# Plain edge stage: source of the column numbers for the one-hot build in the unfiltered pass

A Trainium2 kernel in raw Bass, reviewed for correctness before it was run.

## The reference

~~~python
import numpy as np
import jax
import jax.numpy as jnp
def _softmax(x, axis=-1):
    return jax.nn.softmax(x, axis=axis)
def _gelu(x):
    return jax.nn.gelu(x, approximate=True)
def _silu(x):
    return jax.nn.silu(x)
def _sigmoid(x):
    return jax.nn.sigmoid(x)
def _layernorm(x, axis=-1, eps=1e-05):
    m = jnp.mean(x, axis=axis, keepdims=True)
    v = jnp.var(x, axis=axis, keepdims=True)
    return (x - m) / jnp.sqrt(v + eps)
def _scatter_add(tgt, idx, src, axis=0):
    return tgt.at[idx].add(src)
def _segment_sum(src, seg, n):
    return jax.ops.segment_sum(src, seg, n)
kernel_name = 'mk_gnn_preln_d4_gnn_r16_561742'
def setup_inputs(seed: int=0):
    np.random.seed(seed)
    _w = jnp.asarray
    def _rec_inputs():
        import jax
        import jax.numpy as jnp
        _gk = jax.random.key(seed)
        x = -0.0003713 + 1 * jax.random.normal(jax.random.fold_in(_gk, 1), (6250, 256), jnp.float32)
        src = jax.random.randint(jax.random.fold_in(_gk, 2), (100000,), 0, 6250, jnp.int32)
        dst = jax.random.randint(jax.random.fold_in(_gk, 3), (100000,), 0, 6250, jnp.int32)
        _o = jnp.argsort(dst, stable=True)
        src = src[_o]
        dst = dst[_o]
        edge_attr_128 = -5.16925e-05 + 1.00005 * jax.random.normal(jax.random.fold_in(_gk, 11), (100000, 128), jnp.float32)
        edge_attr_32 = -5.25733e-05 + 1.00007 * jax.random.normal(jax.random.fold_in(_gk, 12), (100000, 32), jnp.float32)
        edge_weight = jax.random.uniform(jax.random.fold_in(_gk, 14), (100000,), jnp.float32, 0.0, 0.999998)
        return (x, src, dst, edge_attr_128, edge_attr_32, edge_weight)
    x, src, dst, edge_attr_128, edge_attr_32, edge_weight = _rec_inputs()
    def _L0_gnn_setup():
        import jax, jax.numpy as jnp
        import numpy as np
        N_NODES = 3125
        N_EDGES = 50000
        D_MODEL = 256
        NUM_HEADS = 8
        HEAD_DIM = D_MODEL // NUM_HEADS
        D_FF = 2 * D_MODEL
        NEG_SLOPE = 0.2
        BN_EPS = 1e-05
        def _batch_norm(h, g, b):
            mean = jnp.mean(h, axis=0)
            var = jnp.mean((h - mean) ** 2, axis=0)
            return (h - mean) * jax.lax.rsqrt(var + BN_EPS) * g + b
        key = jax.random.key(seed)
        ks = jax.random.split(key, 16)
        x = jax.random.normal(ks[0], (N_NODES, D_MODEL), dtype=jnp.float32)
        src = jax.random.randint(ks[1], (N_EDGES,), 0, N_NODES)
        off = jax.random.randint(ks[2], (N_EDGES,), 1, N_NODES)
        dst = (src + off) % N_NODES
        edge_index = jnp.stack([src, dst]).astype(jnp.int64)
        def lin(k, fi, fo):
            s = 1.0 / np.sqrt(fi)
            return jax.random.uniform(k, (fi, fo), jnp.float32, -s, s)
        inp = {'x': x, 'edge_index': edge_index, 'Wq': lin(ks[3], D_MODEL, D_MODEL), 'bq': jnp.zeros((D_MODEL,), jnp.float32), 'Wk': lin(ks[4], D_MODEL, D_MODEL), 'bk': jnp.zeros((D_MODEL,), jnp.float32), 'Wv': lin(ks[5], D_MODEL, D_MODEL), 'bv': jnp.zeros((D_MODEL,), jnp.float32), 'Wo': lin(ks[6], D_MODEL, D_MODEL), 'bo': jnp.zeros((D_MODEL,), jnp.float32), 'W1': lin(ks[7], D_MODEL, D_FF), 'b1': jnp.zeros((D_FF,), jnp.float32), 'W2': lin(ks[8], D_FF, D_MODEL), 'b2': jnp.zeros((D_MODEL,), jnp.float32), 'bn1_g': jnp.ones((D_MODEL,), jnp.float32), 'bn1_b': jnp.zeros((D_MODEL,), jnp.float32), 'bn2_g': jnp.ones((D_MODEL,), jnp.float32), 'bn2_b': jnp.zeros((D_MODEL,), jnp.float32)}
        return inp
    _L0_gnn_all = _L0_gnn_setup()
    _L0_gnn_in = {k: v for k, v in _L0_gnn_all.items() if k in ('Wq', 'bq', 'Wk', 'bk', 'Wv', 'bv', 'Wo', 'bo', 'W1', 'b1', 'W2', 'b2', 'bn1_g', 'bn1_b', 'bn2_g', 'bn2_b')}
    del _L0_gnn_all
    def _L1_gnn_setup():
        import jax, jax.numpy as jnp
        import numpy as np
        PI = float(np.pi)
        CUTOFF = 5.0
        N_NODES, N_EDGES = (3125, 31250)
        HIDDEN, FILTERS, RADIAL = (256, 128, 32)
        key = jax.random.key(seed)
        ks = jax.random.split(key, 12)
        inv = lambda f: 1.0 / np.sqrt(f)
        return {'x': jax.random.normal(ks[0], (N_NODES, HIDDEN), jnp.float32), 'rbf': jax.random.normal(ks[1], (N_EDGES, RADIAL), jnp.float32), 'dists': jax.random.uniform(ks[2], (N_EDGES,), jnp.float32), 'edge_index': jax.random.randint(ks[3], (2, N_EDGES), 0, N_NODES, jnp.int64), 'W_n2m': jax.random.uniform(ks[4], (FILTERS, HIDDEN), jnp.float32, -inv(HIDDEN), inv(HIDDEN)), 'b_n2m': jnp.zeros((FILTERS,), jnp.float32), 'W_r2m': jax.random.uniform(ks[5], (FILTERS, RADIAL), jnp.float32, -inv(RADIAL), inv(RADIAL)), 'b_r2m': jnp.zeros((FILTERS,), jnp.float32), 'W_lin1': jax.random.uniform(ks[6], (FILTERS, FILTERS), jnp.float32, -inv(FILTERS), inv(FILTERS)), 'W_lin2': jax.random.uniform(ks[7], (FILTERS, FILTERS), jnp.float32, -inv(FILTERS), inv(FILTERS)), 'b_lin2': jnp.zeros((FILTERS,), jnp.float32), 'W_m2n': jax.random.uniform(ks[8], (HIDDEN, FILTERS), jnp.float32, -inv(FILTERS), inv(FILTERS))}
    _L1_gnn_all = _L1_gnn_setup()
    _L1_gnn_in = {k: v for k, v in _L1_gnn_all.items() if k in ('W_n2m', 'b_n2m', 'W_r2m', 'b_r2m', 'W_lin1', 'W_lin2', 'b_lin2', 'W_m2n')}
    del _L1_gnn_all
    def _L2_gnn_setup():
        import jax, jax.numpy as jnp
        import numpy as np
        N_NODES = 3125
        N_EDGES = 50000
        IN_DIM = 256
        OUT_DIM = 256
        HEADS = 1
        EDGE_DIM = 128
        NEG_SLOPE = 0.01
        key = jax.random.key(seed)
        ks = jax.random.split(key, 8)
        x = jax.random.normal(ks[0], (N_NODES, IN_DIM), dtype=jnp.float32)
        edge_index = jax.random.randint(ks[1], (2, N_EDGES), 0, N_NODES, dtype=jnp.int64)
        edge_attr = jax.random.normal(ks[2], (N_EDGES, EDGE_DIM), dtype=jnp.float32)
        hc = HEADS * OUT_DIM
        Wn = jax.random.normal(ks[3], (hc, IN_DIM), dtype=jnp.float32) / np.sqrt(IN_DIM)
        bn = jnp.zeros((hc,), dtype=jnp.float32)
        We = jax.random.normal(ks[4], (hc, EDGE_DIM), dtype=jnp.float32) / np.sqrt(EDGE_DIM)
        be = jnp.zeros((hc,), dtype=jnp.float32)
        attn = jax.random.normal(ks[5], (1, HEADS, OUT_DIM), dtype=jnp.float32) * np.sqrt(2.0 / (HEADS * OUT_DIM + 1))
        return {'x': x, 'edge_index': edge_index, 'edge_attr': edge_attr, 'Wn': Wn, 'bn': bn, 'We': We, 'be': be, 'attn': attn}
    _L2_gnn_all = _L2_gnn_setup()
    _L2_gnn_in = {k: v for k, v in _L2_gnn_all.items() if k in ('Wn', 'bn', 'We', 'be', 'attn')}
    del _L2_gnn_all
    def _L3_gnn_setup():
        import jax, jax.numpy as jnp
        import numpy as np
        N_NODES = 3125
        N_EDGES = 50000
        D_IN = 256
        D_OUT = 256
        key = jax.random.key(seed)
        k1, k2, k3 = jax.random.split(key, 3)
        x = jax.random.normal(k1, (N_NODES, D_IN), dtype=jnp.float32)
        edge_index = jax.random.randint(k2, (2, N_EDGES), 0, N_NODES, dtype=jnp.int64)
        W = jax.random.normal(k3, (D_IN, D_OUT), dtype=jnp.float32) * (1.0 / np.sqrt(D_IN))
        b = jnp.zeros((D_OUT,), dtype=jnp.float32)
        return {'x': x, 'edge_index': edge_index, 'W': W, 'b': b}
    _L3_gnn_all = _L3_gnn_setup()
    _L3_gnn_in = {k: v for k, v in _L3_gnn_all.items() if k in ('W', 'b')}
    del _L3_gnn_all
    return {'x': x, 'src': src, 'dst': dst, 'edge_attr_128': edge_attr_128, 'edge_attr_32': edge_attr_32, 'edge_weight': edge_weight, 'L0_gnn_Wq': _L0_gnn_in['Wq'], 'L0_gnn_bq': _L0_gnn_in['bq'], 'L0_gnn_Wk': _L0_gnn_in['Wk'], 'L0_gnn_bk': _L0_gnn_in['bk'], 'L0_gnn_Wv': _L0_gnn_in['Wv'], 'L0_gnn_bv': _L0_gnn_in['bv'], 'L0_gnn_Wo': _L0_gnn_in['Wo'], 'L0_gnn_bo': _L0_gnn_in['bo'], 'L0_gnn_W1': _L0_gnn_in['W1'], 'L0_gnn_b1': _L0_gnn_in['b1'], 'L0_gnn_W2': _L0_gnn_in['W2'], 'L0_gnn_b2': _L0_gnn_in['b2'], 'L0_gnn_bn1_g': _L0_gnn_in['bn1_g'], 'L0_gnn_bn1_b': _L0_gnn_in['bn1_b'], 'L0_gnn_bn2_g': _L0_gnn_in['bn2_g'], 'L0_gnn_bn2_b': _L0_gnn_in['bn2_b'], 'L1_gnn_W_n2m': _L1_gnn_in['W_n2m'], 'L1_gnn_b_n2m': _L1_gnn_in['b_n2m'], 'L1_gnn_W_r2m': _L1_gnn_in['W_r2m'], 'L1_gnn_b_r2m': _L1_gnn_in['b_r2m'], 'L1_gnn_W_lin1': _L1_gnn_in['W_lin1'], 'L1_gnn_W_lin2': _L1_gnn_in['W_lin2'], 'L1_gnn_b_lin2': _L1_gnn_in['b_lin2'], 'L1_gnn_W_m2n': _L1_gnn_in['W_m2n'], 'L2_gnn_Wn': _L2_gnn_in['Wn'], 'L2_gnn_bn': _L2_gnn_in['bn'], 'L2_gnn_We': _L2_gnn_in['We'], 'L2_gnn_be': _L2_gnn_in['be'], 'L2_gnn_attn': _L2_gnn_in['attn'], 'L3_gnn_W': _L3_gnn_in['W'], 'L3_gnn_b': _L3_gnn_in['b']}
def reference(x, src, dst, edge_attr_128, edge_attr_32, edge_weight, L0_gnn_Wq, L0_gnn_bq, L0_gnn_Wk, L0_gnn_bk, L0_gnn_Wv, L0_gnn_bv, L0_gnn_Wo, L0_gnn_bo, L0_gnn_W1, L0_gnn_b1, L0_gnn_W2, L0_gnn_b2, L0_gnn_bn1_g, L0_gnn_bn1_b, L0_gnn_bn2_g, L0_gnn_bn2_b, L1_gnn_W_n2m, L1_gnn_b_n2m, L1_gnn_W_r2m, L1_gnn_b_r2m, L1_gnn_W_lin1, L1_gnn_W_lin2, L1_gnn_b_lin2, L1_gnn_W_m2n, L2_gnn_Wn, L2_gnn_bn, L2_gnn_We, L2_gnn_be, L2_gnn_attn, L3_gnn_W, L3_gnn_b):
    import jax
    import jax.numpy as jnp
    def _L0_gnn_ref(x, edge_index, Wq, bq, Wk, bk, Wv, bv, Wo, bo, W1, b1, W2, b2, bn1_g, bn1_b, bn2_g, bn2_b):
        import jax, jax.numpy as jnp
        import numpy as np
        N_NODES = 3125
        N_EDGES = 50000
        D_MODEL = 256
        NUM_HEADS = 8
        HEAD_DIM = D_MODEL // NUM_HEADS
        D_FF = 2 * D_MODEL
        NEG_SLOPE = 0.2
        BN_EPS = 1e-05
        def _batch_norm(h, g, b):
            mean = jnp.mean(h, axis=0)
            var = jnp.mean((h - mean) ** 2, axis=0)
            return (h - mean) * jax.lax.rsqrt(var + BN_EPS) * g + b
        N = x.shape[0]
        Qh = (x @ Wq + bq).reshape(N, NUM_HEADS, HEAD_DIM)
        Kh = (x @ Wk + bk).reshape(N, NUM_HEADS, HEAD_DIM)
        Vh = (x @ Wv + bv).reshape(N, NUM_HEADS, HEAD_DIM)
        s = jnp.einsum('nhc,nhc->nh', Qh, Kh) / jnp.sqrt(jnp.float32(HEAD_DIM))
        loops = jnp.arange(N, dtype=edge_index.dtype)
        src = jnp.concatenate([edge_index[0], loops])
        dst = jnp.concatenate([edge_index[1], loops])
        alpha = jax.nn.leaky_relu(s[src] + s[dst], NEG_SLOPE)
        m = jax.ops.segment_max(alpha, dst, num_segments=N)
        e = jnp.exp(alpha - m[dst])
        denom = jax.ops.segment_sum(e, dst, num_segments=N)
        a = e / denom[dst]
        msg = Vh[src] * a[:, :, None]
        attn = jax.ops.segment_sum(msg, dst, num_segments=N).reshape(N, D_MODEL)
        h = attn @ Wo + bo
        h = x + h
        h = _batch_norm(h, bn1_g, bn1_b)
        h2 = jax.nn.relu(h @ W1 + b1) @ W2 + b2
        h = _batch_norm(h + h2, bn2_g, bn2_b)
        return h
    def _L1_gnn_ref(x, rbf, dists, edge_index, W_n2m, b_n2m, W_r2m, b_r2m, W_lin1, W_lin2, b_lin2, W_m2n):
        import jax, jax.numpy as jnp
        import numpy as np
        PI = float(np.pi)
        CUTOFF = 5.0
        N_NODES, N_EDGES = (3125, 31250)
        HIDDEN, FILTERS, RADIAL = (256, 128, 32)
        edge_attr = rbf @ W_r2m.T + b_r2m
        h = x @ W_n2m.T + b_n2m
        C = 0.5 * (jnp.cos(dists * (PI / CUTOFF)) + 1.0)
        W = edge_attr * C[:, None]
        h = h @ W_lin1.T
        msg = h[edge_index[0]] * W
        agg = jax.ops.segment_sum(msg, edge_index[1], num_segments=x.shape[0])
        h = agg @ W_lin2.T + b_lin2
        return h @ W_m2n.T
    def _L2_gnn_ref(x, edge_index, edge_attr, Wn, bn, We, be, attn):
        import jax, jax.numpy as jnp
        import numpy as np
        N_NODES = 3125
        N_EDGES = 50000
        IN_DIM = 256
        OUT_DIM = 256
        HEADS = 1
        EDGE_DIM = 128
        NEG_SLOPE = 0.01
        N = x.shape[0]
        H, C = (attn.shape[1], attn.shape[2])
        src, dst = (edge_index[0], edge_index[1])
        h = x @ Wn.T + bn
        e = edge_attr @ We.T + be
        xj = h[src].reshape(-1, H, C)
        ee = e.reshape(-1, H, C)
        a = jax.nn.leaky_relu(jnp.sum((xj + ee) * attn, axis=-1), NEG_SLOPE)
        m = jax.ops.segment_max(a, dst, num_segments=N)
        a = jnp.exp(a - m[dst])
        denom = jax.ops.segment_sum(a, dst, num_segments=N)
        a = a / (denom[dst] + 1e-16)
        msg = (xj * a[..., None]).reshape(-1, H * C)
        out = jax.ops.segment_sum(msg, dst, num_segments=N)
        return jax.nn.relu(out)
    def _L3_gnn_ref(x, edge_index, W, b):
        import jax, jax.numpy as jnp
        import numpy as np
        N_NODES = 3125
        N_EDGES = 50000
        D_IN = 256
        D_OUT = 256
        N = x.shape[0]
        loops = jnp.arange(N, dtype=edge_index.dtype)
        src = jnp.concatenate([edge_index[0], loops])
        dst = jnp.concatenate([edge_index[1], loops])
        deg = jax.ops.segment_sum(jnp.ones_like(dst, dtype=x.dtype), dst, num_segments=N)
        dinv = jax.lax.rsqrt(deg)
        norm = dinv[src] * dinv[dst]
        xw = jnp.matmul(x, W)
        msg = xw[src] * norm[:, None]
        agg = jax.ops.segment_sum(msg, dst, num_segments=N)
        return jax.nn.relu(agg + b)
    edge_index = jnp.stack([src, dst])
    h = jnp.maximum(_layernorm(x, axis=-1), 0.0)
    x = x + _L0_gnn_ref(h, edge_index, L0_gnn_Wq, L0_gnn_bq, L0_gnn_Wk, L0_gnn_bk, L0_gnn_Wv, L0_gnn_bv, L0_gnn_Wo, L0_gnn_bo, L0_gnn_W1, L0_gnn_b1, L0_gnn_W2, L0_gnn_b2, L0_gnn_bn1_g, L0_gnn_bn1_b, L0_gnn_bn2_g, L0_gnn_bn2_b)
    h = jnp.maximum(_layernorm(x, axis=-1), 0.0)
    x = x + _L1_gnn_ref(h, edge_attr_32, edge_weight, edge_index, L1_gnn_W_n2m, L1_gnn_b_n2m, L1_gnn_W_r2m, L1_gnn_b_r2m, L1_gnn_W_lin1, L1_gnn_W_lin2, L1_gnn_b_lin2, L1_gnn_W_m2n)
    h = jnp.maximum(_layernorm(x, axis=-1), 0.0)
    x = x + _L2_gnn_ref(h, edge_index, edge_attr_128, L2_gnn_Wn, L2_gnn_bn, L2_gnn_We, L2_gnn_be, L2_gnn_attn)
    h = jnp.maximum(_layernorm(x, axis=-1), 0.0)
    x = x + _L3_gnn_ref(h, edge_index, L3_gnn_W, L3_gnn_b)
    return x
_drawn_inputs = setup_inputs
def setup_inputs(seed=0):
    import zlib
    import numpy as np
    out = dict(_drawn_inputs(seed))
    spreads = {'L0_gnn_bq': (0.0, 0.8),
     'L0_gnn_bk': (0.0, 0.8),
     'L0_gnn_bv': (0.0, 2.0),
     'L0_gnn_bo': (0.0, 2.0),
     'L0_gnn_b1': (0.0, 0.538),
     'L0_gnn_b2': (0.0, 2.0),
     'L0_gnn_bn1_g': (1.0, 0.538),
     'L0_gnn_bn1_b': (0.0, 0.8),
     'L0_gnn_bn2_g': (1.0, 0.2),
     'L0_gnn_bn2_b': (0.0, 0.1),
     'L1_gnn_b_n2m': (0.0, 0.302),
     'L1_gnn_b_r2m': (0.0, 0.31),
     'L1_gnn_b_lin2': (0.0, 0.273),
     'L2_gnn_bn': (0.0, 0.1),
     'L2_gnn_be': (0.0, 2.0),
     'L3_gnn_b': (0.0, 0.1)}
    factors = {'edge_weight': 8.0, 'L0_gnn_Wq': 8.0, 'L0_gnn_Wk': 8.0}
    for name, (base, spread) in spreads.items():
        noise = np.random.default_rng([zlib.crc32(name.encode()), seed]).standard_normal(out[name].shape)
        drawn = base * np.exp(spread * noise) if base else spread * noise
        out[name] = jnp.asarray(drawn.astype(out[name].dtype))
    for name, factor in factors.items():
        out[name] = (out[name] * factor).astype(out[name].dtype)
    return out
~~~

## The kernel before

This version passed the check below.

Parts that the change does not touch are left out, as marked.

~~~python
from contextlib import ExitStack
import numpy as np
import concourse.bass as bass
from concourse import mybir
F32 = mybir.dt.float32
BF16 = mybir.dt.bfloat16
I32 = mybir.dt.int32
ALU = mybir.AluOpType
ACT = mybir.ActivationFunctionType
AX_X = mybir.AxisListType.X
DVE_ENGINE = mybir.EngineType.DVE
PE_ENGINE = mybir.EngineType.PE
SP_ENGINE = mybir.EngineType.SP
ACT_ENGINE = mybir.EngineType.Activation
POOL_ENGINE = mybir.EngineType.Pool
P = 128
N_NODES, N_EDGES = 6250, 100000
D = 256
HEADS, HEAD_DIM = 8, 32
FF = 512
FILTERS, RADIAL = 128, 32
EDGE_DIM = 128
NB = -(-N_NODES // P)
N_PAD = NB * P
LAST = N_NODES - (NB - 1) * P
TILES = -(-N_EDGES // P)
GROUPS = -(-TILES // P)
E_PAD = GROUPS * P * P
G = 8
RING = 4
BATCHES = -(-(TILES + NB - 1) // G)
TURNS = BATCHES // RING
STEPS = (BATCHES + 4) * G
HALF = STEPS // 2
SLOTS = G * P
NO_NODE = 1 << 24
BIG = 1e30
ROWS_OUT = 4
LN_EPS = BN_EPS = 1e-5
ATT0_SLOPE, ATT2_SLOPE = 0.2, 0.01
CUTOFF = 5.0
ROUNDER = 1.5 * 2.0 ** 23
ROW0 = D + HEADS
ACC_W = D + 2 * HEADS + 1
ROW2 = D + 2
CHUNK = 448
CHUNKS = N_PAD // CHUNK
CONST = {}
# ... lines 49 to 52 left out
CONST_W = _at
COLS = {}
# ... lines 55 to 59 left out
COLS_W = _at
# ... lines 61 to 78 left out
def build(nc, inp, out):
    top = ExitStack()
    with top:
        carriers = nc.alloc_semaphore("carriers")
        held = []
        def sem(name):
            held.append(nc.alloc_semaphore(name))
# ... lines 86 to 90 left out
        def sb(stack, name, shape, dt=F32):
            return stack.enter_context(nc.sbuf_tensor(name, shape, dt))
        def scratch(name, shape, dt=F32):
            return nc.dram_tensor(name, shape, dt, kind="Internal").ap()
# ... lines 95 to 100 left out
        banks = top.enter_context(nc.psum_tensor("banks", [P, 8, 512], F32))
        const = sb(top, "const", [P, CONST_W])
        cols = sb(top, "cols", [P, COLS_W])
        X = sb(top, "X", [P, NB, D])
# ... lines 105 to 131 left out
        with st:
# ... lines 133 to 165 left out
            with nc.Block() as blk:
# ... lines 167 to 255 left out
                def _(sp):
# ... lines 257 to 266 left out
                    sp.dma_start(key_line[1:1 + GROUPS * P * P].rearrange("(g p e) -> p g e", p=P, e=P), key_row[:, :, :]).then_inc(key_out, 16)
                    sp.dma_start(key_line[0:1].unsqueeze(0), mark[:, :]).then_inc(key_out, 16)
                    sp.wait_ge(key_out, 32)
                    sp.dma_start(key_prev[:, :, :], key_line[0:GROUPS * P * P].rearrange("(g p e) -> p g e", p=P, e=P)).then_inc(key_back, 16)
                    sp.wait_ge(restart_ready, 1)
                    sp.dma_start(restart_line[0:GROUPS * P * P].rearrange("(g p e) -> p g e", p=P, e=P), restart[:, :, :]).then_inc(restart_out, 16)
                    sp.dma_start(restart_line[GROUPS * P * P:].unsqueeze(0), mark_b[:, :]).then_inc(restart_out, 16)
                    sp.wait_ge(restart_out, 32)
                    with nc.allow_non_contiguous_dma(reason="one word of each batch"):
                        sp.dma_start(goes_on_b[:, :].unsqueeze(2), restart_line[0:(BATCHES + 1) * SLOTS].rearrange("(o j e) -> o j e", o=1, e=SLOTS)[:, :, 0:1]).then_inc(goes_on_in, 16)
                    sp.wait_ge(x_in, 16)
                    sp.wait_ge(bias_in, 16)
# ... lines 279 to 321 left out
        VAR_STEP, COEF_STEP = 3, 5
        def node_stage(tag, weights, weight_cols, load_extra, pe_mm, pe_mm2, dve_row, act_mid, pool_extra, table, row_w, row_init, extra_alloc):
            st = ExitStack()
            with st:
# ... lines 326 to 339 left out
                S = dict(w=w, h=h, hT=hT, row=row, extra=extra, product=product, row_ready=row_ready, chain=chain, mid_product=mid_product,
                         mid_ready=mid_ready, hT_ready=hT_ready, row_taken=row_taken)
                with nc.Block() as blk:
# ... lines 343 to 362 left out
                    def _(act):
# ... lines 364 to 374 left out
                        def block(b, u, more):
                            if more:
                                normed(b + 1, 1 - u)
                            act.wait_ge(turned, ready(b))
                            act.wait_ge(mid_product if act_mid else product, free(b))
                            nc.scalar.copy(hT[:, u, :, :], banks[:, u, 0:D].rearrange("p (f n) -> p f n", f=2)).then_inc(hT_ready, 1)
                            if act_mid and (later(b)):
# ... lines 382 to 489 left out
        def keep_own(pool, b, u, S):
            pool.wait_ge(S["row_ready"], ready(b))
            nc.gpsimd.tensor_copy(acc[:, bass.ds(b, 1), 0:D].squeeze(1), S["row"][:, u, :]).then_inc(S["row_taken"], 1)
        def gather_batches(pool, table, width, rows, stage, staged, gathered, summed_tile, ahead):
            def gather(n, u):
                pool.wait_ge(summed_tile, summed(n - RING, G - 1))
                pool.sem_inc(carriers, 1)
                pool.wait_ge(staged, n + 1)
                pool.sem_inc(carriers, 1)
                for q in range(G):
# ... lines 500 to 506 left out
            for u in range(RING):
                pool.wait_ge(gathered[u], 16 * G * (TURNS + (u < ahead)))
        def stage_indices(act, n, u, stage, staged, gathered):
            if later(n, RING - 1):
                act.wait_ge(gathered[u], arrived(n - RING, u))
            nc.scalar.copy(stage[:, u, :], src_idx[:, bass.ds(n * G, G)]).then_inc(staged, 1)
        def arrived(n, u):
            return (n - u) * (16 * G // RING) + 16 * G
# ... lines 515 to 518 left out
        def summed(j, q):
            return (j + RING) * G + q + 1
        def sum_tile(pe, j, q, onehot, rows, summed_tile, added, width):
            pe.wait_ge(added, j * G + q + 1)
            nc.tensor.matmul(banks[:, 2 + q % 4, 0:width], onehot, rows, start=True, stop=True).then_inc(summed_tile, 1)
        def add_tile(dve, j, q, block, summed_tile, added, width):
            dve.wait_ge(summed_tile, summed(j, q))
            dve.wait_ge(added, j * G + q + 4)
            at = acc[:, bass.ds(block, 1), 0:width].squeeze(1)
            nc.vector.tensor_tensor(at, at, banks[:, 2 + q % 4, 0:width], ALU.add).then_inc(added, 1)
        def softmax_edges(tag, table, row_w, sum_w, heads):
            many = heads > 1
            slope = ATT0_SLOPE if many else ATT2_SLOPE
            GH = G * heads
            ring_w = max(row_w, sum_w)
            st = ExitStack()
            with st:
# ... lines 536 to 555 left out
                (staged, apart_ready, hot_ready, val_ready, val_turned, scan_fwd, scan_ready, max_turned, leaky_ready, power_ready, ends_ready, exp_ready,
                 weighted, delta_ready, scale_ready, scaled, summed_tile, added, logit_ready) = (sem(f"{tag}_{n}") for n in (
                     "staged", "apart_ready", "hot_ready", "val_ready", "val_turned", "scan_fwd", "scan_ready", "max_turned", "leaky_ready",
                     "power_ready", "ends_ready", "exp_ready", "weighted", "delta_ready", "scale_ready", "scaled", "summed_tile", "added", "logit_ready"))
                if many:
                    hotT_psum, hotT_ready, dst_scores, sums_ready, own_ready = (sem(f"{tag}_{n}") for n in (
                        "hotT_psum", "hotT_ready", "dst_scores", "sums_ready", "own_ready"))
                scan_psum = banks[0:heads, 0:2, :].rearrange("h b e -> h (b e)")
                DST_AT, MAX_AT = 0, 128
                with nc.Block() as blk:
                    @blk.gpsimd
                    def _(pool):
                        gather_batches(pool, table, row_w, rows, stage, staged, gathered, summed_tile, 2)
                    @blk.sync
                    def _(sp):
# ... lines 571 to 581 left out
                    def _(act):
                        def one_hot(n, u):
                            if later(n):
                                act.wait_ge(hot_ready, n)
                            for q in range(G):
                                last = nc.scalar.activation(apart[:, q, :], iota_n, ACT.Abs, bias=dst_loc[:, bass.ds(n * G + q, 1)], scale=-1.0)
                            last.then_inc(apart_ready, 1)
                            act.wait_ge(apart_ready, n + 1)
                            nc.scalar.activation(hot[:, u, :, :], apart[:, :, :], ACT.Relu, bias=ones[:, 0:1], scale=-1.0).then_inc(hot_ready, 1)
                        def keep_hotT(n):
                            for g in range(G // 4):
# ... lines 593 to 600 left out
                        def exponent(n, u):
                            act.wait_ge(power_ready, n + 1)
                            if many:
                                to = rows[:, u, :, D:D + 2 * HEADS].rearrange("p t (c h) -> p c t h", c=2)
                                nc.scalar.activation(to, power[:, :, :].rearrange("p c (t h) -> p c t h", t=G), ACT.Exp).then_inc(exp_ready, 1)
                            else:
                                nc.scalar.activation(weight[:, u, :], power[:, 0, :], ACT.Exp).then_inc(exp_ready, 1)
                                act.wait_ge(hot_ready, n + 1)
                                act.wait_ge(exp_ready, n + 1)
                                act.wait_ge(summed_tile, summed(n - 2, G - 1))
                                for q in range(G):
                                    nc.scalar.activation(weighted_hot[:, u % 2, q, :], hot[:, u, q, :], ACT.Copy, scale=weight[:, u, q:q + 1]).then_inc(weighted, 1)
                            if many:
                                act.wait_ge(leaky_ready, n + 2)
# ... lines 615 to 621 left out
                        for n in range(RING):
                            stage_indices(act, n, n, stage, staged, gathered)
                        for n in range(3):
                            one_hot(n, n)
                        act.wait_ge(hot_ready, 3)
                        if many:
                            keep_hotT(0)
# ... lines 629 to 633 left out
                        with edge_turns(nc, ACT_ENGINE) as i:
                            for r in range(RING):
                                j = i * RING + r
                                stage_indices(act, j + RING, r, stage, staged, gathered)
                                if many:
                                    own_logit(j + 1)
# ... lines 640 to 644 left out
                    def _(pe):
                        pe.sem_inc(summed_tile, RING * G)
                        def turn_hot(n, u, g):
                            if g == 0:
                                pe.wait_ge(hot_ready, n + 1)
                                if later(n, 1):
                                    pe.wait_ge(scale_ready, n - 1)
                            if later(n) or g > 0:
                                pe.wait_ge(hotT_ready, n * (G // 4) + g)
                            for q in range(4 * g, 4 * g + 4):
                                last = nc.tensor.transpose(banks[:, 6, (q % 4) * P:(q % 4 + 1) * P], hot[:, u, q, :], ident)
                            last.then_inc(hotT_psum, 1)
                        def dst_side(n):
# ... lines 658 to 678 left out
                        def delta(n, u):
                            pe.wait_ge(hot_ready, n + 1)
                            pe.wait_ge(ends_ready, n + 1)
                            if later(n):
                                pe.wait_ge(scale_ready, n)
                            before, first = hot[:, (u - 1) % RING, G - 1, :], hot[:, u, 0, :]
                            nc.tensor.matmul(banks[:, 6, 0:heads], before, ends[:, u, 1, :], start=True, stop=False)
                            nc.tensor.matmul(banks[:, 6, 0:heads], first, ends[:, u, 0, :], start=False, stop=True).then_inc(delta_ready, 1)
                        def sums_of(j, u, q):
                            if many:
                                if q == 0:
                                    pe.wait_ge(weighted, j + 1)
                                by = hot[:, u, q, :]
                            else:
                                pe.wait_ge(weighted, j * G + q + 1)
                                by = weighted_hot[:, u % 2, q, :]
                            sum_tile(pe, j, q, by, rows[:, u, q, 0:sum_w], summed_tile, added, sum_w)
                        if many:
                            for n in range(2):
# ... lines 698 to 700 left out
                                if n == 0:
                                    turn_val(0)
                        else:
                            turn_val(0)
                        turn_max(0)
# ... lines 706 to 727 left out
                    def _(dve):
                        v = nc.vector
                        dve.sem_inc(scan_ready, 2)
                        dve.sem_inc(added, 4)
                        v.memset(maxes[:, :], 0.0).then_inc(scan_fwd, 1)
                        v.memset(leaky[:, :, :, :], 0.0)
                        v.memset(hot[:, RING - 1, :, :], 0.0)
                        if many:
                            v.memset(rows[:, :, :, ACC_W - 1:ACC_W], 1.0)
# ... lines 737 to 741 left out
                        def value(n, u):
                            dve.wait_ge(gathered[u], arrived(n, u))
                            if many:
                                dve.wait_ge(dst_scores, n + 1)
                                v.tensor_tensor(val[:, :].rearrange("p (t h) -> p t h", t=G), rows[:, u, :, D:ROW0],
                                                at_dst_psum.rearrange("p (t h) -> p t h", t=G), ALU.max).then_inc(val_ready, 1)
                            else:
                                v.tensor_tensor(sums[:, 0, :].unsqueeze(2), rows[:, u, :, D + 1:D + 2], edge_q[:, bass.ds(n * G, G)].unsqueeze(2), ALU.add).then_inc(logit_ready, 1)
                                dve.wait_ge(logit_ready, n + 1)
                                v.scalar_tensor_tensor(val[:, :], sums[:, 0, :], slope, sums[:, 0, :], ALU.mult, ALU.max).then_inc(val_ready, 1)
# ... lines 752 to 765 left out
                        def take_max(n, u):
                            dve.wait_ge(max_turned, n + 1)
                            if many:
                                v.tensor_tensor(sums[:, 2, :], top_of, at_dst[:, :], ALU.add).then_inc(sums_ready, 1)
                            else:
                                if later(n):
                                    dve.wait_ge(exp_ready, n)
# ... lines 773 to 778 left out
                        def powers(n, u):
                            dve.wait_ge(leaky_ready, n + 2)
                            if many:
                                v.tensor_tensor(power[:, :, :], leaky[:, u, 0:2, :], leaky[:, u, 2, :].unsqueeze(1).broadcast_to([P, 2, GH]),
                                                ALU.subtract).then_inc(power_ready, 1)
                                return
                            v.tensor_scalar(ends[:, u, 0, :], leaky[:, u, 2, 0:1], same_first[:, bass.ds(n, 1)], None, ALU.mult)
                            v.tensor_scalar(ends[:, u, 1, :], leaky[:, (u - 1) % RING, 2, GH - 1:GH], same_last[:, bass.ds(n, 1)], None, ALU.mult).then_inc(ends_ready, 1)
                        def weigh(n, u):
                            dve.wait_ge(exp_ready, n + 1)
                            to = rows[:, u, :, 0:D].rearrange("p t (h c) -> p t h c", h=HEADS)
                            e = rows[:, u, :, D:ROW0].unsqueeze(3).broadcast_to([P, G, HEADS, HEAD_DIM])
                            v.tensor_tensor(to, to, e, ALU.mult).then_inc(weighted, 1)
                        def rescale(j, block):
                            dve.wait_ge(scale_ready, j + 1)
                            dve.wait_ge(added, j * G + 4)
                            if many:
                                num = acc[:, bass.ds(block, 1), 0:D].squeeze(1).rearrange("p (h c) -> p h c", h=HEADS)
                                den = acc[:, bass.ds(block, 1), D:D + 2 * HEADS].squeeze(1).rearrange("p (c h) -> p c h", c=2)
                                v.tensor_tensor(num, num, scale_to[:, :].unsqueeze(2).broadcast_to([P, HEADS, HEAD_DIM]), ALU.mult)
                                v.tensor_tensor(den, den, scale_to[:, :].unsqueeze(1).broadcast_to([P, 2, HEADS]), ALU.mult).then_inc(scaled, 1)
                            else:
                                at = acc[:, bass.ds(block, 1), 0:sum_w].squeeze(1)
                                v.tensor_scalar(at, at, scale_to[:, 0:1], None, ALU.mult).then_inc(scaled, 1)
# ... lines 803 to 819 left out
                        with edge_turns(nc, DVE_ENGINE) as i:
                            for r in range(RING):
                                j, u, un, w = i * RING + r, r, (r + 1) % RING, (r + 1) % 2
                                blocks = load_blocks(DVE_ENGINE, j)
                                def add(q):
                                    add_tile(dve, j, q, blocks[q], summed_tile, added, sum_w)
                                rescale(j, blocks[0])
                                scan_on(j + 1, w)
                                add(0)
                                scan_back(j + 1, w)
                                add(1)
                                if many:
                                    logit(j + 1, un)
                                add(2)
                                take_max(j + 1, un)
                                add(3)
                                if many:
                                    leak(j + 1, un)
                                add(4)
                                powers(j + 1, un)
                                add(5)
                                value(j + 2, (r + 2) % RING)
                                add(6)
                                if many:
                                    keep_dst()
                                add(7)
                                if many:
                                    weigh(j + 1, un)
        def plain_edges(tag, table, width, filtered):
            st = ExitStack()
            with st:
                rows = sb(st, f"{tag}_rows", [P, RING, G, width])
                stage = sb(st, f"{tag}_stage", [P, RING, G], I32)
                hot = sb(st, f"{tag}_hot", [P, RING, G, P])
                if filtered:
                    scaled = sb(st, f"{tag}_scaled", [P, 2, G, RADIAL + 1])
                    edge_in = sb(st, f"{tag}_edge_in", [P, RING, G, EDGE_DIM + RADIAL])
                    scaledT = sb(st, f"{tag}_scaledT", [3 * (RADIAL + 1), 2, 3, P])
                    wr = sb(st, f"{tag}_wr", [3 * (RADIAL + 1), 3 * FILTERS])
                    we = sb(st, f"{tag}_we", [P, 2 * EDGE_DIM])
                    attn = sb(st, f"{tag}_attn", [P, 2, P])
                    we_attn = sb(st, f"{tag}_we_attn", [P, EDGE_DIM])
                    be_attn = sb(st, f"{tag}_be_attn", [P, 1])
                    logit_part = sb(st, f"{tag}_logit_part", [P, G, EDGE_DIM])
                gathered = [sem(f"{tag}_gathered{u}") for u in range(RING)]
                staged, hot_ready, summed_tile, added = (sem(f"{tag}_{n}") for n in ("staged", "hot_ready", "summed_tile", "added"))
                if filtered:
                    edge_ready = [sem(f"{tag}_edge_in{u}") for u in range(RING)]
                    (scaled_ready, turned, scaledT_ready, filters, filtered_rows, logits, products, w_in, attn_ready,
                     we_attn_psum, we_attn_ready) = (sem(f"{tag}_{n}") for n in (
                         "scaled_ready", "turned", "scaledT_ready", "filters", "filtered_rows", "logits", "products", "w_in",
                         "attn_ready", "we_attn_psum", "we_attn_ready"))
                    by_bank = ((0, 0, 3, 0), (1, 3, 6, 0), (0, 6, 7, 3), (1, 7, 8, 3))
                with nc.Block() as blk:
                    @blk.gpsimd
                    def _(pool):
                        gather_batches(pool, table, width, rows, stage, staged, gathered, summed_tile, 1)
                    if filtered:
                        @blk.sync
                        def _(sp):
                            for to, name in ((wr, "w_r2m"), (we, "we")):
                                sp.dma_start(to[:, :], inp[name]).then_inc(w_in, 16)
                            def load(n, u):
                                tiles = nc.values_load_multi_w_load_instructions(
                                    step_tile[0:1, bass.ds(n * G, G)], engines=[SP_ENGINE], min_val=0, max_val=TILES - 1,
                                    skip_runtime_bounds_check_because="clamped when they were made")[1]
                                sp.wait_ge(scaled_ready, n + 1)
                                sp.sem_inc(carriers, 1)
                                sp.wait_ge(logits, n + 1)
                                sp.sem_inc(carriers, 1)
                                for q in range(G):
                                    sp.dma_start(edge_in[:, u, q, :], inp["edge_attr"][bass.ds(tiles[q] * P, P), :]).then_inc(edge_ready[u], 16)
                            for n in range(2):
                                load(n, n)
                            with edge_turns(nc, SP_ENGINE) as i:
                                for r in range(RING):
                                    load(i * RING + r + 2, (r + 2) % RING)
                            for u in range(RING):
                                sp.wait_ge(edge_ready[u], 16 * G * (TURNS + (u < 2)))
                    @blk.scalar
                    def _(act):
                        if filtered:
                            act.sem_inc(scaledT_ready, 2)
                        def keep_scaledT(n, w):
                            act.wait_ge(turned, ready(n))
                            act.wait_ge(filters, free(n))
                            nc.scalar.copy(scaledT[:, w, :, :], banks[0:3 * (RADIAL + 1), 6 + w, 0:3 * P].rearrange("p (g e) -> p g e", g=3)).then_inc(scaledT_ready, 1)
                        for n in range(RING):
                            stage_indices(act, n, n, stage, staged, gathered)
                        if filtered:
                            keep_scaledT(0, 0)
                            keep_scaledT(1, 1)
                        with edge_turns(nc, ACT_ENGINE) as i:
                            for r in range(RING):
                                stage_indices(act, i * RING + r + RING, r, stage, staged, gathered)
                                if filtered:
                                    keep_scaledT(i * RING + r + 2, r % 2)
                    @blk.tensor
                    def _(pe):
                        pe.sem_inc(summed_tile, RING * G)
                        if filtered:
                            pe.sem_inc(turned, 2)
                            pe.sem_inc(filters, 2)
# ... lines 923 to 927 left out
                            last.then_inc(we_attn_psum, 1)
                            pe.wait_ge(we_attn_ready, 1)
                        def turn_scaled(n, w):
                            pe.wait_ge(scaled_ready, n + RING + 1)
                            pe.wait_ge(scaledT_ready, free(n))
                            for g, q in enumerate((0, 3, 5)):
                                last = nc.tensor.transpose(banks[0:3 * (RADIAL + 1), 6 + w, g * P:(g + 1) * P],
                                                           scaled[:, w, q:q + 3, :].rearrange("p q c -> p (q c)"), ident)
                            last.then_inc(turned, 1)
                        def make_filters(n, w):
                            pe.wait_ge(scaledT_ready, ready(n))
                            if later(n):
                                pe.wait_ge(filtered_rows, n)
                            for bank, q0, q1, at in by_bank:
                                g, c = min(q0 // 3, 2), (q0 - (0, 3, 5)[min(q0 // 3, 2)])
                                last = nc.tensor.matmul(banks[:, bank, at * P:(at + q1 - q0) * P], scaledT[:, w, g, :],
                                                        wr[:, c * FILTERS:(c + q1 - q0) * FILTERS], start=True, stop=True)
                            last.then_inc(filters, 1)
                        def sums_of(j, u, q):
                            if q == 0:
                                if filtered:
                                    pe.wait_ge(filtered_rows, j + 1)
                                else:
                                    pe.wait_ge(gathered[u], arrived(j, u))
                                pe.wait_ge(hot_ready, j + 1)
                            sum_tile(pe, j, q, hot[:, u, q, :], rows[:, u, q, :], summed_tile, added, width)
                        if filtered:
                            turn_scaled(0, 0)
                            turn_scaled(1, 1)
                            make_filters(0, 0)
                        with edge_turns(nc, PE_ENGINE) as i:
                            for r in range(RING):
                                j, u = i * RING + r, r
                                for q in range(G // 2):
                                    sums_of(j, u, q)
                                if filtered:
                                    make_filters(j + 1, (r + 1) % 2)
                                for q in range(G // 2, G):
                                    sums_of(j, u, q)
                                if filtered:
                                    turn_scaled(j + 2, r % 2)
                    @blk.vector
                    def _(dve):
                        v = nc.vector
                        dve.sem_inc(added, 4)
                        if filtered:
                            dve.sem_inc(logits, RING)
                            dve.sem_inc(scaled_ready, RING)
                            for k in range(2):
                                last = v.tensor_scalar(attn[:, k, :], ones[:, :], col("attn", k), None, ALU.mult)
                            last.then_inc(attn_ready, 1)
                            dve.wait_ge(we_attn_psum, 1)
                            v.tensor_copy(we_attn[:, :], banks[:, 2, 0:EDGE_DIM])
                            v.tensor_copy(be_attn[:, :], banks[:, 2, EDGE_DIM:EDGE_DIM + 1]).then_inc(we_attn_ready, 1)
                            dve.wait_ge(we_attn_ready, 1)
                        def one_hot(n, u):
                            where = dst_loc[:, bass.ds(n * G, G)]
                            v.tensor_tensor(hot[:, u, :, :], iota_n.unsqueeze(1).broadcast_to([P, G, P]),
                                            where.unsqueeze(2).broadcast_to([P, G, P]), ALU.is_equal).then_inc(hot_ready, 1)
                        def scale_radial(n, u, w):
                            dve.wait_ge(edge_ready[u], arrived(n, u))
                            dve.wait_ge(turned, free(n))
                            by = cutoff[:, bass.ds(n * G, G)].unsqueeze(2)
                            v.tensor_copy(scaled[:, w, :, RADIAL:], by)
                            v.tensor_tensor(scaled[:, w, :, 0:RADIAL], edge_in[:, u, :, EDGE_DIM:], by.broadcast_to([P, G, RADIAL]), ALU.mult).then_inc(scaled_ready, 1)
                        def filter_rows(n, u, part):
                            if part == 0:
                                dve.wait_ge(gathered[u], arrived(n, u))
                                dve.wait_ge(filters, ready(n))
                            for bank, q0, q1, at in by_bank[2 * part:2 * part + 2]:
                                to = rows[:, u, q0:q1, :]
                                last = v.tensor_tensor(to, to, banks[:, bank, at * P:(at + q1 - q0) * P].rearrange("p (q f) -> p q f", q=q1 - q0), ALU.mult)
                            if part == 1:
                                last.then_inc(filtered_rows, 1)
                        def logit_products(n, u):
                            dve.wait_ge(edge_ready[u], arrived(n, u))
                            dve.wait_ge(logits, n + RING)
                            v.tensor_tensor(logit_part[:, :, :], edge_in[:, u, :, 0:EDGE_DIM], we_attn[:, :].unsqueeze(1).broadcast_to([P, G, EDGE_DIM]), ALU.mult).then_inc(products, 1)
                        def edge_logits(n):
                            dve.wait_ge(products, n + 1)
                            v.tensor_reduce(edge_q[:, bass.ds(n * G, G)], logit_part[:, :, :], AX_X, ALU.add).then_inc(logits, 1)
                        one_hot(0, 0)
                        if filtered:
                            for n in range(2):
                                scale_radial(n, n, n)
                                logit_products(n, n)
                                edge_logits(n)
                            for part in range(2):
                                filter_rows(0, 0, part)
                        with edge_turns(nc, DVE_ENGINE) as i:
                            for r in range(RING):
                                j, u, un, u2 = i * RING + r, r, (r + 1) % RING, (r + 2) % RING
                                blocks = load_blocks(DVE_ENGINE, j)
                                def add(q):
                                    add_tile(dve, j, q, blocks[q], summed_tile, added, width)
                                if filtered:
                                    logit_products(j + 2, u2)
                                add(0)
                                if filtered:
                                    edge_logits(j + 2)
                                add(1)
                                one_hot(j + 1, un)
                                add(2)
                                if filtered:
                                    filter_rows(j + 1, un, 0)
                                add(3)
                                if filtered:
                                    filter_rows(j + 1, un, 1)
                                add(4)
                                if filtered:
                                    scale_radial(j + 2, u2, r % 2)
                                for q in range(5, G):
                                    add(q)
                        if filtered:
                            dve.wait_ge(logits, BATCHES + 2 + RING)
                            v.tensor_scalar(edge_q[:, 0:(BATCHES + 2) * G], edge_q[:, 0:(BATCHES + 2) * G], be_attn[:, 0:1], None, ALU.add)
        def column_stats(dve, RT, part, i, width, last, done):
            dve.wait_ge(done, ready(i))
            for f in range(2):
                nc.vector.bn_stats(part[:, f, bass.ds(i, 1), :].squeeze(1), RT[:, f, bass.ds(i * width, last if isinstance(i, int) else width)])
        def column_norm(dve, part, count, whole, scaling, gamma, beta, steps, root_ready):
            v = nc.vector
# ... lines 1050 to 1064 left out
        BN_VAR_STEP = 2
# ... lines 1066 to 1068 left out
        def layer0_tail():
            st = ExitStack()
            with st:
                RT = sb(st, "RT", [P, 2, N_PAD])
# ... lines 1073 to 1078 left out
        def attention_out(RT, part, whole, scaling):
            st = ExitStack()
            with st:
# ... lines 1082 to 1095 left out
                DEG_STEP = 2
                with nc.Block() as blk:
# ... lines 1098 to 1154 left out
                    def _(dve):
# ... lines 1156 to 1167 left out
                        link(v.reciprocal(per_node[:, 0, :], per_node[:, 0, :]))
                        link(v.tensor_tensor(own[:, :, :], acc[:, :, D + HEADS:D + 2 * HEADS], per_node[:, 0, :].unsqueeze(2).broadcast_to([P, NB, HEADS]), ALU.mult))
                        link(v.tensor_tensor(own[:, :, :], own[:, :, :], per_node[:, 1, :].unsqueeze(2).broadcast_to([P, NB, HEADS]), ALU.add))
                        link(v.tensor_tensor(share[:, :, :], acc[:, :, D:ROW0], own[:, :, :], ALU.add))
                        dve.wait_ge(root, 1)
                        v.reciprocal(dinv[:, :], per_node[:, 2, :])
                        link(v.reciprocal(share[:, :, :], share[:, :, :]))
                        def by_head(ap, b):
                            return ap[:, bass.ds(b, 1), :].squeeze(1).unsqueeze(2).broadcast_to([P, HEADS, HEAD_DIM])
                        def split(ap):
                            return ap.rearrange("p (h c) -> p h c", h=HEADS)
# ... lines 1179 to 1198 left out
        def feed_forward(RT, part, whole, scaling):
            st = ExitStack()
            with st:
# ... lines 1202 to 1207 left out
                M = FF // P
# ... lines 1209 to 1407 left out
        def gcn_out():
            st = ExitStack()
            with st:
                part = sb(st, "gc_part", [P, 2, D])
                part_ready, updated, out_done = (sem(f"gc_{n}") for n in ("part_ready", "updated", "out_done"))
                OUT = 4
# ... lines 1414 to 1467 left out
def kernel(**inputs):
# ... lines 1469 to 1510 left out
    inp = {n: nc.dram_tensor(f"in_{n}", v.shape, mybir.dt.from_np(v.dtype), kind="ExternalInput").ap() for n, v in arrays.items()}
    out = nc.dram_tensor("out", (N_NODES, D), F32, kind="ExternalOutput").ap()
# ... lines 1513 to 1516 left out
~~~

## The change

In the unfiltered edge pass, the GCN layer, the Vector engine compares a row of column numbers with each edge's local destination to build its one-hot tiles. The change copies that row once into an idle PSUM bank and lets every comparison read it there, so the instruction keeps only one SBUF input. With one SBUF input the Vector engine should no longer hold the read interface it shares with GpSimd, which issues the row gathers of the same loop. The filtered pass uses its PSUM banks for other work and keeps reading the SBUF constant.

~~~diff
--- before.py
+++ after.py
@@ -861,9 +861,9 @@
                     we_attn = sb(st, f"{tag}_we_attn", [P, EDGE_DIM])
                     be_attn = sb(st, f"{tag}_be_attn", [P, 1])
                     logit_part = sb(st, f"{tag}_logit_part", [P, G, EDGE_DIM])
                 gathered = [sem(f"{tag}_gathered{u}") for u in range(RING)]
-                staged, hot_ready, summed_tile, added = (sem(f"{tag}_{n}") for n in ("staged", "hot_ready", "summed_tile", "added"))
+                staged, hot_ready, summed_tile, added, columns_ready = (sem(f"{tag}_{n}") for n in ("staged", "hot_ready", "summed_tile", "added", "columns_ready"))
                 if filtered:
                     edge_ready = [sem(f"{tag}_edge_in{u}") for u in range(RING)]
                     (scaled_ready, turned, scaledT_ready, filters, filtered_rows, logits, products, w_in, attn_ready,
                      we_attn_psum, we_attn_ready) = (sem(f"{tag}_{n}") for n in (
@@ -969,8 +969,12 @@
                     @blk.vector
                     def _(dve):
                         v = nc.vector
                         dve.sem_inc(added, 4)
+                        columns = iota_n if filtered else banks[:, 6, 0:P]
+                        if not filtered:
+                            v.tensor_copy(columns, iota_n).then_inc(columns_ready, 1)
+                            dve.wait_ge(columns_ready, 1)
                         if filtered:
                             dve.sem_inc(logits, RING)
                             dve.sem_inc(scaled_ready, RING)
                             for k in range(2):
@@ -981,9 +985,9 @@
                             v.tensor_copy(be_attn[:, :], banks[:, 2, EDGE_DIM:EDGE_DIM + 1]).then_inc(we_attn_ready, 1)
                             dve.wait_ge(we_attn_ready, 1)
                         def one_hot(n, u):
                             where = dst_loc[:, bass.ds(n * G, G)]
-                            v.tensor_tensor(hot[:, u, :, :], iota_n.unsqueeze(1).broadcast_to([P, G, P]),
+                            v.tensor_tensor(hot[:, u, :, :], columns.unsqueeze(1).broadcast_to([P, G, P]),
                                             where.unsqueeze(2).broadcast_to([P, G, P]), ALU.is_equal).then_inc(hot_ready, 1)
                         def scale_radial(n, u, w):
                             dve.wait_ge(edge_ready[u], arrived(n, u))
                             dve.wait_ge(turned, free(n))
~~~

## The check

The check is the build for the chip, then a run in the instruction-level simulator with its race detector on. The run must end, and the outputs must be finite and agree with the reference within bounds. The ways it can end:

A. it passes
B. a data race: two accesses to the same memory (SBUF, PSUM or DRAM) that nothing orders, a PSUM bank conflict among them
C. a semaphore race: a wait that different increments can meet, or an increment or clear that is not ordered with a wait and can change what the wait sees
D. deadlock or hang: instructions wait on each other for ever, whether the build finds the cycle, the simulator stops, or the run times out
E. NaN or inf turns up in an output or on the way
F. wrong values: finite, but they differ from the reference by more than the check allows
G. a read of memory that was never written or still holds another tile's data, or an access out of bounds
H. the build refuses the kernel: no space, an operand or instruction that the hardware rules do not allow, or a check of the builder such as low-precision accumulation
I. the chip stops the program with an error

## The review, before the run

**PSUM bank 6, the new buffer.** The writer is `v.tensor_copy(columns, iota_n)`, once, on the Vector engine. The only readers are the `one_hot` comparisons on the same engine.
- In this pass `sum_tile` writes `banks[:, 2 + q % 4, 0:width]`, which is banks 2 to 5. `add_tile` reads the same four.
- The other users of banks 6 and 7, `turn_scaled` and `keep_scaledT`, run only under `if filtered`. So do `make_filters` (banks 0 and 1) and the `we_attn` product (bank 2).
- In the unfiltered pass ScalarE runs only `stage_indices`, which touches no PSUM.
- So no other engine touches bank 6 in this block. The matmuls' `start=True` affects only the bank written, so bank 6's data survives every trip.

**Earlier use of bank 6.** `softmax_edges` puts `turn_hot` and `delta` there, in an earlier `nc.Block()`. The new copy waits for nothing inside its own block, so it relies on the order between blocks. The old code names no earlier block either: the first `sum_tile` writes bank 2 after waits on `gathered`, `hot_ready` and `added` of its own block. The `delta` group also closes with `stop=True`.

**Write before read on one engine.** Program order alone would not make this safe. The copy carries `.then_inc(columns_ready, 1)` and `dve.wait_ge(columns_ready, 1)` follows before `one_hot(0, 0)`. There is one increment, one wait and target 1. Nothing writes the bank later, so the loop needs no further wait. The wait depends only on the copy in front of it, so it cannot block for ever.

**The new semaphore.** It is allocated in both calls and stays unused when `filtered` is true, which is harmless. It goes through the same `sem()` helper as the others. The unfiltered call now holds 9 semaphores of its own: 4 `gathered` and 5 named. `softmax_edges` with many heads holds 30. If the omitted helper never frees semaphores, two more count against the 256 on the core, of which some are reserved. This cannot be settled from the lines shown, but the `held` list suggests release per stage.

**Operand rules.**
- `banks[:, 6, 0:P]` is a [128, 128] fp32 pattern, 512 bytes inside one 2 KiB bank.
- `unsqueeze(1).broadcast_to([P, G, P])` gives a zero-step middle dim over 8 tiles, the same shape as with `iota_n`. The partition dim stays first.
- The comparison has one PSUM input and one SBUF input. The Trainium skill's page on PSUM allows a Vector instruction at most one PSUM tensor input.
- The copy writes a 4-byte dtype, as a PSUM write from this engine must.
- All operands start at partition 0, so the hazard of inputs in different quadrants does not arise.

**The `hot` ring.** `one_hot(j + 1, un)` keeps its place and its `hot_ready` increment. Counts stay at one before the loop plus one per batch, against `pe.wait_ge(hot_ready, j + 1)`. Reuse after four batches is still covered, because each `add_tile` waits for the matching `summed_tile`.

**Numerics.** The copy moves small integers 0 to 127 in fp32, which is exact. `is_equal` therefore gives the same ones and zeros. The copy covers all 128 columns on all 128 partitions, so nothing unwritten is read.

**Filtered call.** `columns = iota_n` leaves the instruction as it was.

**Intent.** The Trainium skill's page on SBUF says a Vector instruction with two SBUF inputs contends with a GpSimd read, so dropping one matches the purpose. PSUM reads may cost more per instruction, but the result does not depend on it.

**Least trusted place:** the first write of bank 6, which rests on the barrier between blocks, together with the unseen semaphore allocation. The barrier already protects banks 2 to 5 in the passing version.

Chances: A 94%, B 2%, C 0.5%, D 0.5%, E 0.3%, F 0.7%, G 0.5%, H 1.3%, I 0.2%.

Forecast: A.

## The result

The version passed the check. It also gave the right result on a Trainium2 chip.

## An earlier try

An earlier version of this change failed with a data race:

~~~text
PsumBankConflict: PSUM bank conflict (core 0): DVE READ(banks) and the earlier Activation READ(banks) both use PSUM bank 6, partitions 0-31, and nothing orders them: the earlier instruction is Activation instruction #2447 and engine DVE is only synchronized with Activation instructions through #2445. Two engines may not access one 2048-byte PSUM bank within the same 32-partition quadrant at the same time, reads included and whether or not their bytes overlap (here partitions 0-98 on Activation and 0-127 on DVE): the bank is one single-ported RAM per partition and the hardware does not arbitrate. On trn2 the NEFF runs to completion and NRT reports TRAINIUM_NC_ERROR_TYPE_PSUM_COLLISION (NRT_EXEC_COMPLETED_WITH_ERR, code 1004), a colliding read can return corrupted data and a colliding Activation or DVE write is mostly dropped; measured for every pairing of a PE write, an Activation read or write and a DVE read or write in one block, clean across quadrants and across banks. Order the two with a semaphore wait, or put them on different banks. (neuron-cc's scheduler fences such pairs, in a pass concourse does not run; Tile serializes the accesses to each PSUM bank.)
[cut]
~~~

From that version to this one:

~~~diff
--- before.py
+++ after.py
@@ -964,21 +964,22 @@
                                     make_filters(j + 1, (r + 1) % 2)
                                 for q in range(G // 2, G):
                                     sums_of(j, u, q)
                                 if filtered:
                                     turn_scaled(j + 2, r % 2)
                     @blk.vector
                     def _(dve):
                         v = nc.vector
                         dve.sem_inc(added, 4)
-                        columns = banks[:, 6, 512 - P:512]
-                        v.tensor_copy(columns, iota_n).then_inc(columns_ready, 1)
-                        dve.wait_ge(columns_ready, 1)
+                        columns = iota_n if filtered else banks[:, 6, 0:P]
+                        if not filtered:
+                            v.tensor_copy(columns, iota_n).then_inc(columns_ready, 1)
+                            dve.wait_ge(columns_ready, 1)
                         if filtered:
                             dve.sem_inc(logits, RING)
                             dve.sem_inc(scaled_ready, RING)
                             for k in range(2):
                                 last = v.tensor_scalar(attn[:, k, :], ones[:, :], col("attn", k), None, ALU.mult)
                             last.then_inc(attn_ready, 1)
                             dve.wait_ge(we_attn_psum, 1)
                             v.tensor_copy(we_attn[:, :], banks[:, 2, 0:EDGE_DIM])
                             v.tensor_copy(be_attn[:, :], banks[:, 2, EDGE_DIM:EDGE_DIM + 1]).then_inc(we_attn_ready, 1)
~~~

## Which parts matter

Each of these was run through the same check:

- the change without its part at lines 985 to 985 (from `v.tensor_tensor(hot[:, u, :, :], iota_n.unsqueeze(1).broadcast_to([P, `) of the kernel before: passed the check

## Why

**Bank 6 against the other engines.** This is the riskiest place, and the earlier try decides it. That try used `columns = banks[:, 6, 512 - P:512]` in both calls of `plain_edges`. Columns 384 to 511 miss the bytes that the filtered pass uses, since `keep_scaledT` reads `banks[0:3 * (RADIAL + 1), 6 + w, 0:3 * P]`, which is 99 partitions and columns 0 to 383. They do not miss the bank. The race detector named "PSUM bank 6, partitions 0-31", with "partitions 0-98 on Activation and 0-127 on DVE", two reads with no byte in common.

The missing order can be traced in code. Before `one_hot(j + 1, un)` the Vector engine has run `add(0)` and `add(1)`, which wait on tensor sums. On TensorE those sums follow `make_filters` for batch j, which waits on `scaledT_ready`. TensorE calls `make_filters(j + 1, (r + 1) % 2)` only after four sums of trip j. So at `one_hot(j + 1, un)` nothing tells the Vector engine that `keep_scaledT` for batch j + 1 has finished, and for even j + 1 that copy reads bank 6. The Vector engine learns it later, in `filter_rows(j + 1, un, 0)`. The values of `ready` and `free` are in lines left out, but the tool message agrees with this reading.

**What repairs it.** `columns = iota_n if filtered else banks[:, 6, 0:P]` and `if not filtered:` keep the Vector engine off bank 6 in the filtered call. In the unfiltered call `keep_scaledT`, `turn_scaled` and `make_filters` are all behind `if filtered`. The remaining PSUM traffic is `banks[:, 2 + q % 4, 0:width]`, banks 2 to 5. Bank 6 then has one engine for the whole block. Had `columns` been placed at columns 0 to 127 of bank 2, the first `sum_tile` would have overwritten it (not run).

**The first write of bank 6 in the block.** Earlier stages use this bank on other engines, and the new copy waits for none of them by name. The run without the part at line 985 still makes the copy and its wait, but the comparisons read `iota_n`. It passed, so the detector found no conflict between the copy alone and what runs before it. The full version passed with the reads added. The mechanism that orders one `nc.Block()` after another is not printed.

**Copy before comparison.** `v.tensor_copy(columns, iota_n).then_inc(columns_ready, 1)` and `dve.wait_ge(columns_ready, 1)` order the write before the first read on the same engine. One increment meets one wait, before the loop. No version without the wait is shown, so whether the detector would flag its absence is not run.

**Values and operands.** The copy fills 128 fp32 columns on 128 partitions, and small integers are exact, so the comparison gives the same ones and zeros. It has one PSUM input and one SBUF input, and the build accepted the zero-step broadcast on the PSUM side. The two passing runs show that the check accepts either PSUM or SBUF as the source.

**Not settled.** No timing is shown, so nothing tells whether the change reaches its aim. The order in which the two calls run is in lines left out.

## On a chip

The version also gave the right result on a Trainium2 chip, so the simulator pass leaves no correctness question open for that run. It leaves the gain open: the Trainium skill's page on SBUF says a Vector instruction with two SBUF inputs contends with a GpSimd instruction that reads SBUF, but no measured time shows whether these gathers go faster.

## The review in hindsight

The review forecast A and was right. The step that decided it was to list every user of banks 6 and 7 and find each one behind a condition: "The other users of banks 6 and 7, `turn_scaled` and `keep_scaledT`, run only under `if filtered`." Together with "banks 2 to 5" for `sum_tile`, that leaves one engine on bank 6, which is what the earlier try lacked. It counted by bank and not by bytes, which was the right unit.

It named the first write of bank 6 and the unseen semaphore allocation as the least trusted place. The run without line 985 passed with that write in place. The earlier try failed inside the loop, in the filtered call. The review gave that call one line, "`columns = iota_n` leaves the instruction as it was", which is correct; the guard behind it is what the earlier try lacked. The doubt over semaphores was marked as open and was closed by the build.

## What to carry to other kernels

When a constant moves into an idle PSUM bank, list every engine that touches the bank in each configuration of the shared code, not only in the one the change is for. Free columns are not enough: the earlier try shared no byte with the ScalarE read and still failed, because two engines may not use one bank in the same 32-partition quadrant unordered, reads included. If one configuration uses the bank for other work, choose the source by configuration, as this version does, or order every read of the constant with waits against the other engines' accesses to that bank, both those before it and those after it, and check that none of them writes over the constant.
